# A change to a kernel

A Trainium2 kernel in raw Bass. Each change is traced through the code before it is run; then its result is given, and at the end why.

## The inputs

From the reference program:

~~~python
kernel_name = 'mk_decoder_postln_d2_seqx_r8_e9dd71'
~~~

The reference program's inputs, by name, type and shape:

~~~text
x: float32 [4, 256, 256]
ctx_1024: float32 [4, 256, 128]
fside_BxSx2_0: float32 [4, 256, 2]
L0_attn_Wq: float32 [256, 1024]
L0_attn_Wk: float32 [256, 1024]
L0_attn_Wv: float32 [256, 2048]
L0_attn_Wg: float32 [256, 2048]
L0_attn_Ws: float32 [256, 1024]
L0_attn_Wo: float32 [2048, 256]
L0_attn_g_norm_weight: float32 [128]
L0_xattn_in_proj_w: float32 [256, 128]
L0_xattn_conv_w: float32 [256, 4]
L0_xattn_conv_b: float32 [256]
L0_xattn_x_proj_w: float32 [40, 256]
L0_xattn_dt_proj_w: float32 [256, 8]
L0_xattn_dt_proj_b: float32 [256]
L0_xattn_A_log: float32 [256, 16]
L0_xattn_D: float32 [256]
L0_ffn_w_router: float32 [64, 256]
L0_ffn_wg: float32 [64, 256, 176]
L0_ffn_wv: float32 [64, 256, 176]
L0_ffn_wo: float32 [64, 176, 256]
L0_ffn_swg: float32 [256, 176]
L0_ffn_swv: float32 [256, 176]
L0_ffn_swo: float32 [176, 256]
L1_attn_wq: float32 [256, 256]
L1_attn_bq: float32 [256]
L1_attn_wk: float32 [256, 256]
L1_attn_bk: float32 [256]
L1_attn_wv: float32 [256, 256]
L1_attn_bv: float32 [256]
L1_attn_wo: float32 [256, 256]
L1_attn_bo: float32 [256]
L1_xattn_Wq: float32 [256, 256]
L1_xattn_Wkv: float32 [128, 512]
L1_xattn_Wout: float32 [256, 256]
L1_xattn_bout: float32 [256]
L1_ffn_c_fc: float32 [256, 1024]
L1_ffn_c_proj: float32 [256, 1024]
~~~

## The kernel

This version passes the check below. Parts that the changes do not touch are left out, as marked.

~~~python
import itertools
from contextlib import ExitStack
import numpy as np
import concourse.bass as bass
from concourse import mybir
F32 = mybir.dt.float32
BF16 = mybir.dt.bfloat16
ALU = mybir.AluOpType
ACT = mybir.ActivationFunctionType
AX = mybir.AxisListType
P = 128
B, T, D = 4, 256, 256
TOK = B * T
# ... lines 14 to 21 left out
ET = DI // P
XD = DR + 2 * DS
E, TOPK, F = 64, 6, 176
FH = F // 2
FP = 96
SC = E + 2
NJ = 4
OVER = TOK * TOPK // P
NBLK = E + OVER
COLS = NBLK + NJ
FIXED = E // NJ
RING = 2
# ... lines 34 to 115 left out
def build(nc, a, out):
    with ExitStack() as ctx:
        mem = [ctx]
        def sb(name, shape, dt=F32):
            return mem[-1].enter_context(nc.sbuf_tensor(name, shape, dt))
        def sem(name):
            return ctx.enter_context(nc.semaphore(name))
        ps = ctx.enter_context(nc.psum_tensor("ps", [P, 8, 512], F32))
# ... lines 124 to 126 left out
        ident = sb("ident", [P, P])
# ... lines 128 to 159 left out
        on = sb("on", [P, TILES * 2, DV])
# ... lines 161 to 199 left out
        aux = drive[:, 0:ET]
        aux2 = drive[:, ET:2 * ET]
        mem.pop()
        attn_mem.close()
        x_wkv = sb("x_wkv", [P, 2 * D])
        x_wq = sb("x_wq", [P, KD, D])
        x_wo = sb("x_wo", [P, KD, D])
        x_bo = sb("x_bo", [P, D])
        ident_bf = sb("ident_bf", [P, P], BF16)
        head_sel = sb("head_sel", [P, P])
        pos = sb("pos", [P, TILES, 2])
        ang = sb("ang", [P, TILES, 2, 4])
        turns = sb("turns", [P, TILES, 2, 4])
        cos_sin = sb("cos_sin", [P, TILES, 2, 4])
        x_v = sb("x_v", [P, TILES, D])
        k_st = sb("k_st", [P, TILES, XH, SLOT], BF16)
        moe_mem = ExitStack()
        mem.append(moe_mem)
        key_f32 = sb("key_f32", [P, TILES, D])
        U32 = mybir.dt.uint32
        w_router = sb("w_router", [P, KD, E])
        iota = sb("iota", [P, P])
        tok_id = sb("tok_id", [P, TILES])
        tri_bf = sb("tri_bf", [P, P], BF16)
        ones_bf = sb("ones_bf", [P, P], BF16)
        top_logit = sb("top_logit", [P, TILES])
        score_sum = sb("score_sum", [P, TILES])
        score = sb("score", [P, TILES, SC])
        score_rest = sb("score_rest", [P, TILES, SC])
        top8 = sb("top8", [P, TILES, 8])
        chosen = sb("chosen", [P, TILES, E])
        chosen_bf = sb("chosen_bf", [P, TILES, E], BF16)
        blocks = sb("blocks", [P, E])
        blk_end = sb("blk_end", [P, E])
        blk_row = sb("blk_row", [P, E])
        place = sb("place", [P, TILES, E])
        place8 = sb("place8", [P, TILES, 8])
        slot = sb("slot", [P, TILES, TOPK])
        slot_blk = sb("slot_blk", [P, TILES, TOPK])
        slot_row = sb("slot_row", [P, TILES, TOPK])
        late = sb("late", [P, E])
        blk_expert = sb("blk_expert", [P, 1])
        expert_row = sb("expert_row", [1, P], mybir.dt.int32)
        groups_f = sb("groups_f", [1, 1])
        groups = sb("groups", [1, 2], mybir.dt.int32)
        tok_of = sb("tok_of", [P, COLS], U32)
        tok_cur = sb("tok_cur", [P, NJ], U32)
        tok_code = sb("tok_code", [P, TILES, TOPK])
        spare = sb("spare", [P, COLS])
        row_of = sb("row_of", [P, COLS], U32)
        row_cur = sb("row_cur", [P, NJ], U32)
        row_last = sb("row_last", [P, NJ], U32)
        pick = sb("pick", [P, TOPK, E])
        pick_w = sb("pick_w", [P, TILES, TOPK])
        blk_base = sb("blk_base", [P, E])
        far_base = sb("far_base", [P, E])
        over_gap = sb("over_gap", [P, E])
        hot_mem = ExitStack()
        mem.append(hot_mem)
        row_hot = sb("row_hot", [P, 2, TOPK, P])
        blk_hot = sb("blk_hot", [P, 2, TOPK, COLS])
        code_f, tok_f = blk_hot[:, 0, 0], blk_hot[:, 0, 1]
        prob = row_hot[:].rearrange("p a k n -> p (a k n)")[:, 0:TILES * E].rearrange("p (t e) -> p t e", t=TILES)
        mem.pop()
        hot_mem.close()
        key_rot = sb("key_rot", [P, 2, 2, P])
        key_part = sb("key_part", [P, 3, TILES, D], BF16)
        yg = key_part[:].rearrange("p a b c -> p (a b c)").bitcast(F32).rearrange("p (n d) -> p n d", d=CHUNK * D)
        l_wq = sb("l_wq", [P, KD, D])
        l_wkv = sb("l_wkv", [P, KD, 2 * D])
        l_wo = sb("l_wo", [P, KD, D])
        l_bq = sb("l_bq", [P, 2, KD])
        l_bkv = sb("l_bkv", [P, 2 * D])
        l_bo = sb("l_bo", [P, D])
        head_mask = sb("head_mask", [P, KVW])
        loop_mem = ExitStack()
        mem.append(loop_mem)
        w_gv = sb("w_gv", [P, RING * NJ, KD, 2 * F])
        w_dn = sb("w_dn", [FP, RING * NJ, 2, D])
        y_out = sb("y_out", [P, 2, NJ, D])
# ... lines 280 to 286 stand in the diff
        y_sh = sb("y_sh", [P, TILES, D])
        mem.pop()
        loop_mem.close()
        lqT = sb("lqT", [P, KD, TOK])
        lq_low = sb("lq_low", [P, KD, 512])
        lk = sb("lk", [P, TILES, D])
        lv = sb("lv", [P, TILES, D])
        kv = sb("kv", [P, B * KD, KVW])
        l_den = sb("l_den", [P, TILES, KD, LB])
        l_out = sb("l_out", [P, TILES, D])
        lk_low = l_out
        mem.pop()
        moe_mem.close()
        last_mem = ExitStack()
        mem.append(last_mem)
        rot = sb("rot", [P, 2, 2, 512])
        q_rot = sb("q_rot", [P, TILES, D])
        q_st = sb("q_st", [P, TILES, XH, SLOT], BF16)
        v_cols = sb("v_cols", [P, 2, 2, 4, QUAD])
        att_raw = sb("att_raw", [P, RAW, 256])
        part = sb("part", [P, 3, TILES, D], BF16)
        row_max = sb("row_max", [P, XPAIRS * 16])
        shift = sb("shift", [P, 2, 3, 32], BF16)
        shT = sb("shT", [32, 2, 3 * P], BF16)
        probT = sb("probT", [P, 8, 2, 2 * P])
        x_den = sb("x_den", [P, 2, 256])
        f_cols = sb("f_cols", [P, 3, 2])
        f_sum, f_scale, f_inv = (f_cols[:, n] for n in range(3))
        q_in = sb("q_in", [P, KD, HF], BF16)
        q_out = sb("q_out", [P, KH, D], BF16)
        qsT = k_st[:].rearrange("p a b c -> p (a b c)").rearrange("p (n t) -> p n t", n=XPAIRS)
        row_max4 = row_max[:].rearrange("p (u h m) -> p u h m", u=HALVES, h=2)
        f_in = rot[:].rearrange("p a b c -> p (a b c)").rearrange("p (k n) -> p k n", k=KD)
        f_out = q_rot
        hid_int = rot[:].rearrange("p a b c -> p (a b c)").rearrange("p (t d) -> p t d", d=D)
        x_part = part[:].rearrange("p a b c -> p a (b c)").rearrange("p a (k n) -> p a k n", k=KD)
        hid_f = q_rot[:].rearrange("p a b -> p (a b)").rearrange("p (a b) -> p a b", a=2)
        hid_r = q_st[:].rearrange("p a b c -> p (a b c)").bitcast(F32)[:, 0:2 * HF].rearrange("p (a b) -> p a b", a=2)
        hid_q = hid_int.rearrange("p a b -> p (a b)").bitcast(BF16).rearrange("p (a b) -> p a b", a=4)
        f_max = sb("f_max", [P, 4])
        f_rmax = sb("f_rmax", [P, 4])
        f_back = sb("f_back", [P, 4])
        ksT = sb("ksT", [P, XPAIRS, TOK], BF16)
        mem.pop()
        last_mem.close()
        x_dram = nc.dram_tensor("x_dram", (TOK, D), F32).ap()
        y_dram = nc.dram_tensor("y_dram", (RANKS * TOK + 2 * NJ * P, D), F32).ap()
        shift_dram = nc.dram_tensor("shift_dram", (HALVES, 3, 32 * P), BF16).ap()
        x_dbl_dram = nc.dram_tensor("x_dbl_dram", (XD, TOK), F32).ap()
        x_loaded = sem("x_loaded")
        const_loaded = sem("const_loaded")
        const_set = sem("const_set")
        qks_loaded = sem("qks_loaded")
        vg_loaded = sem("vg_loaded")
        wo_loaded = sem("wo_loaded")
        proj_ready = sem("proj_ready")
        qk_copied = sem("qk_copied")
        s_clipped = sem("s_clipped")
        eT_ready = sem("eT_ready")
        zT_ready = sem("zT_ready")
        lnz_ready = sem("lnz_ready")
        scores_ready = sem("scores_ready")
        scores_masked = sem("scores_masked")
        e_turned = sem("e_turned")
        e_copied = sem("e_copied")
        okT_ready = sem("okT_ready")
        ok_turned = sem("ok_turned")
        zi_ready = sem("zi_ready")
        slots_ready = sem("slots_ready")
        slots_shifted = sem("slots_shifted")
        slots_exp = sem("slots_exp")
        tanh_ready = sem("tanh_ready")
        gate_ready = sem("gate_ready")
        w_turned = sem("w_turned")
        wT_copied = sem("wT_copied")
        read_ready = sem("read_ready")
        read_masked = sem("read_masked")
        o_ready = sem("o_ready")
        squares_ready = sem("squares_ready")
        squares_read = sem("squares_read")
# ... lines 367 to 411 left out
        gathered = [sem(f"gathered{j}") for j in range(NJ)]
        w_loaded = [sem(f"w_loaded{j}") for j in range(NJ)]
        y_stored = [sem(f"y_stored{j}") for j in range(NJ)]
        wkv_loaded = sem("wkv_loaded")
        xg_turned = sem("xg_turned")
# ... lines 417 to 481 left out
        def used_groups(engine):
            engine.wait_ge(route_vec, 6)
            return engine.value_load(groups[0:1, 0:1], min_val=FIXED + 1, max_val=NBLK // NJ)
        @block.sync
        def _(sp):
# ... lines 487 to 493 left out
            for dst, src in ((ident, "ident"), (tri, "tri"), (gn_half, "gnorm")):
# ... lines 495 to 545 left out
            def load_block(e, j, gv, dn):
                sp.dma_start(gv, a["w_gv"][bass.ds(e, 1)].rearrange("a p k n -> (a p) k n")).then_inc(w_loaded[j], 16)
                sp.dma_start(dn, a["w_dn"][bass.ds(e, 1)].rearrange("a p k n -> (a p) k n")).then_inc(w_loaded[j], 16)
            for r in range(RING):
                for j in range(NJ):
                    if r:
                        sp.wait_ge(w_loaded[j], 32 * r)
                    load_block(r * NJ + j, j, w_gv[:, r * NJ + j], w_dn[:, r * NJ + j])
            sp.wait_ge(normed, 16)
            sp.dma_start(x_dram.rearrange("(t p) d -> p t d", p=P), xres[:]).then_inc(x_stored, 16)
# ... lines 556 to 561 left out
            with sp.Fori(0, FIXED // RING - 1) as d:
                for r in range(RING):
                    for j in range(NJ):
                        sp.wait_ge(down_copied, at(d * RING + r, NJ, j + 1) + TILES)
                        sp.sem_inc(load_due, 1)
                        sp.wait_ge(w_loaded[j], at(d, 32 * RING, 32 * (r + RING)))
                        sp.sem_inc(load_due, 1)
                        load_block(d * (RING * NJ) + ((r + RING) * NJ + j), j, w_gv[:, r * NJ + j], w_dn[:, r * NJ + j])
            sp.wait_ge(route_act, 3)
            used = used_groups(sp)
            with sp.Fori(FIXED, used) as i:
                for j in range(NJ):
                    e = sp.value_load(expert_row[0:1, bass.ds(i * NJ + (j - E), 1)], min_val=0, max_val=E - 1)
                    buf = bass.ds((i & 1) * NJ + j, 1)
                    sp.wait_ge(down_copied, at(i - RING, NJ, j + 1) + TILES)
# ... lines 577 to 579 left out
                    load_block(e, j, w_gv[:, buf].rearrange("p a k n -> p (a k) n"),
                               w_dn[:, buf].rearrange("p a k n -> p (a k) n"))
# ... lines 582 to 584 left out
            for j in range(NJ):
                sp.wait_ge(y_stored[j], at(used, 16, 0))
# ... lines 587 to 613 left out
        def _(pe):
# ... lines 615 to 661 left out
            def step(i, last_pair):
# ... lines 663 to 665 left out
                for n in range(2):
                    for t in range(4):
                        c = (4 * n + t) * P
                        last = nc.tensor.transpose(ps[:, X + n, t * P:(t + 1) * P], eT[:, c:c + P], ident[:])
# ... lines 670 to 701 left out
                for n in range(2):
                    for t in range(4):
                        c = (4 * n + t) * P
                        last = nc.tensor.transpose(ps[:, X + n, t * P:(t + 1) * P], okT[:, c:c + P], ident[:])
# ... lines 706 to 711 left out
                for n in range(2):
                    for t in range(4):
                        r = 4 * n + t
                        last = nc.tensor.transpose(ps[:, Y + n, t * P:(t + 1) * P],
                                                   slot_exp[:, 2 * r:2 * r + 2, :].rearrange("p a b -> p (a b)"), ident[:])
# ... lines 717 to 747 left out
                def turn(b):
# ... lines 749 to 751 left out
                    for h in range(2):
                        for t in range(2):
                            last = nc.tensor.transpose(ps[:, AB + b % 2, (2 * h + t) * P:(2 * h + t + 1) * P],
                                                       on[:, 2 * (2 * b + t) + h, :], ident[:])
# ... lines 756 to 787 left out
            for i in range(PAIRS):
                step(i, i == PAIRS - 1)
            pe.wait_ge(wkv_loaded, 16)
            pe.wait_ge(oT_copied, B * PAIRS)
            def project_keys(tiles):
                for t in tiles:
                    if t >= 4:
                        pe.wait_ge(xv_copied, t - 3)
                    mm(bank(t % 4), ctxT[:, t * P:(t + 1) * P], x_wkv[:], start=True, stop=True).then_inc(xproj_ready, 1)
            project_keys(range(TILES))
            def turn_x(n):
                for b in range(B):
                    pe.wait_ge(normed, 8 * n + 2 * b + 2)
                    for k in range(KD):
                        for t in range(2):
                            last = nc.tensor.transpose(ps[:, b, k * 256 + t * P:k * 256 + (t + 1) * P],
                                                       xres[:, 2 * b + t, k * P:(k + 1) * P], ident[:])
                    last.then_inc(x_turned, 1)
            for b in range(B):
                pe.wait_ge(y_gated, b + 1)
                for t in range(2):
                    mm(ps[:, X + b, t * 256:t * 256 + 256], ident[:], xres[:, 2 * b + t, :], start=True, stop=False)
                    for e in range(ET):
                        last = mm(ps[:, X + b, t * 256 + e * P:t * 256 + (e + 1) * P], v[:, 2 * b + e, t * P:(t + 1) * P],
                                  ident[:], start=False, stop=(e == ET - 1))
                last.then_inc(y_turned, 1)
            pe.wait_ge(xv_copied, TILES)
            turn_x(1)
            pe.wait_ge(moe_consts, 96)
            for t in range(TILES):
                if t % 2 == 0:
                    pe.wait_ge(xT_copied, t // 2 + 1)
                for k in range(KD):
                    last = mm(ps[:, X, t * E:(t + 1) * E], xT[:, k, t * P:(t + 1) * P], w_router[:, k, :],
                              start=(k == 0), stop=(k == KD - 1))
            last.then_inc(route_mm, 1)
            def gate_up(j, x_of, w):
                for k in range(KD):
                    last = mm(ps[:, j, 0:2 * F], x_of(k), w(k), start=(k == 0), stop=(k == KD - 1))
                last.then_inc(gv_ready, 1)
            def turn_hid(n, j, bk):
                pe.wait_ge(hid_ready, n + 1)
                for f in range(2):
                    last = nc.tensor.transpose(ps[0:FH, bk, f * P:(f + 1) * P], hid[:, j, f * FH:(f + 1) * FH], ident[:])
                last.then_inc(hid_turned, 1)
            def down(n, j, bk, w):
                pe.wait_ge(hidT_copied, n + 1)
                for f in range(2):
                    last = mm(ps[:, bk, 256:512], hidT[:, j, f * P:(f + 1) * P], w(f), start=(f == 0), stop=(f == 1))
                last.then_inc(down_ready, 1)
            def shared_up(tiles):
                for t in tiles:
                    if t >= NJ:
                        pe.wait_ge(down_copied, t - NJ + 1)
                    gate_up(t % NJ, lambda k: xT[:, k, t * P:(t + 1) * P], lambda k: sh_gv[:, k, :])
            def shared_down(tiles):
                for t in tiles:
                    turn_hid(t, t % NJ, t % NJ)
                for t in tiles:
                    down(t, t % NJ, t % NJ, lambda f: sh_dn[:, f, :])
            pe.wait_ge(layer_loaded, 128)
            shared_up(range(NJ))
            pe.wait_ge(route_vec, 2)
            pe.wait_ge(pool_set, 6)
            for t in range(TILES):
                for q in range(t + 1):
                    last = mm(ps[:, X + 1, t * E:(t + 1) * E], ones_bf[:] if q < t else tri_bf[:], chosen_bf[:, q, :],
                              start=(q == 0), stop=(q == t))
            for t in range(TILES):
                last = mm(ps[:, Y, 0:E], ones_bf[:], chosen_bf[:, t, :], start=(t == 0), stop=(t == TILES - 1))
            last.then_inc(route_mm, 1)
            shared_down(range(NJ))
            shared_up(range(NJ, TILES))
            for n in range(TILES * TOPK):
                t, k = n // TOPK, n % TOPK
                pe.wait_ge(hot_scaled, n + 1)
                last = mm(ps[:, Y + 1, 0:COLS], row_hot[:, t % 2, k, :], blk_hot[:, t % 2, k, :], start=(n == 0),
                          stop=(n == TILES * TOPK - 1))
                if k == TOPK - 1:
                    last.then_inc(hot_used, 1)
# ... lines 868 to 879 stand in the diff
                    pe.wait_ge(down_copied, at(i, NJ, j + 1) + TILES - NJ)
                    gate_up(2 * j + 1, lambda k: xgT[:, j, k * P:(k + 1) * P], lambda k: gv(j, k))
                def turn_up(j):
                    turn_hid(i * NJ + (j + TILES), j, 2 * j + 1)
                for j in range(NJ):
                    up_g(j)
                    if j >= 2:
# ... lines 887 to 905 stand in the diff
            pe.wait_ge(down_copied, at(used, NJ, 0) + TILES)
            pe.wait_ge(xgT_copied, at(used, NJ, NJ))
            def turn_key(n, bk):
                for t in range(TILES):
                    last = nc.tensor.transpose(bank(bk).bitcast(BF16)[:, t * P:(t + 1) * P],
                                               k_st[:, t, 2 * n:2 * n + 2, :].rearrange("p a b -> p (a b)"), ident_bf[:])
                last.then_inc(heads_turned, 1)
            pe.wait_ge(stacked, 6)
            for n in range(EARLY_KEYS):
                if n >= 8 and n % 2 == 0:
                    pe.wait_ge(ksT_copied, (n - 8) // 2 + 1)
                elif n >= 8:
                    pe.wait_ge(keys_moved, (n - 9) // 2 + 1)
                turn_key(n, n % 8)
            pe.wait_ge(ksT_copied, EARLY_KEYS // 2)
            pe.wait_ge(keys_moved, EARLY_KEYS // 2)
            def turn_added(b):
                pe.wait_ge(normed, 16 + 2 * b + 2)
                if b:
                    pe.wait_ge(xT_copied, 4 * TURN["x2"] + b)
                for k in range(KD):
                    for t in range(2):
                        last = nc.tensor.transpose(ps[:, 0, k * 256 + t * P:k * 256 + (t + 1) * P],
                                                   xres[:, 2 * b + t, k * P:(k + 1) * P], ident[:])
                last.then_inc(x_turned, 1)
            def project_q(b):
                c = slice((b % 2) * 256, (b % 2) * 256 + 256)
                for m in range(KD):
                    for k in range(KD):
                        last = mm(ps[:, 4 + 2 * m + b // 2, c], l_wq[:, k, m * P:(m + 1) * P],
                                  xT[:, k, b * 256:(b + 1) * 256], start=(k == 0), stop=(k == KD - 1))
                    last.then_inc(lproj_ready, 1)
            def project_kv(t):
                pe.wait_ge(xT_copied, 4 * TURN["x2"] + t // 2 + 1)
                if t >= 2:
                    pe.wait_ge(lkv_added, 2 * (t - 2) + 2)
                for k in range(KD):
                    last = mm(bank(1 + t % 2), xT[:, k, t * P:(t + 1) * P], l_wkv[:, k, :], start=(k == 0), stop=(k == KD - 1))
                last.then_inc(lproj_ready, 1)
            def keys_values(b):
                pe.wait_ge(k_done, 2 * b + 2)
                if b:
                    pe.wait_ge(kv_masked, LINEAR_VEC["kv", b - 1])
                for m in range(KD):
                    c, o = slice(m * P, (m + 1) * P), 256 * m
                    for t in range(2):
                        mm(ps[:, 3, o:o + P], lk[:, 2 * b + t, c], lv[:, 2 * b + t, c], start=(t == 0), stop=(t == 1))
                    for t in range(2):
                        last = mm(ps[:, 3, o + P:o + KVW], lk[:, 2 * b + t, c], ones[:, 0:LB], start=(t == 0), stop=(t == 1))
                last.then_inc(kv_ready, 1)
            def read_state(t):
                b = t // 2
                pe.wait_ge(elu_done, 2 * b + 2)
                pe.wait_ge(kv_masked, LINEAR_VEC["kv", b])
                if t < 2:
                    pe.wait_ge(elu_split, 8)
                elif t < 4:
                    pe.wait_ge(kv_masked, LINEAR_VEC["read", t - 2])
                elif t > 4:
                    pe.wait_ge(kv_masked, LINEAR_VEC["read", t - 3])
                for m in range(KD):
                    last = mm(ps[:, READ_BANK[t], m * KVW:(m + 1) * KVW], lqT[:, m, t * P:(t + 1) * P], kv[:, KD * b + m, :],
                              start=True, stop=True)
                last.then_inc(kv_ready, 1)
            def turn_batch(src, b, bk):
                for k in range(KD):
                    for t in range(2):
                        last = nc.tensor.transpose(ps[:, bk, k * 256 + t * P:k * 256 + (t + 1) * P],
                                                   src[:, 2 * b + t, k * P:(k + 1) * P], ident[:])
                last.then_inc(x_turned, 1)
            def turn_read(b):
                pe.wait_ge(kv_masked, LINEAR_VEC["read", 2 * b + 1])
                if b < 2:
                    pe.wait_ge(elu_split, 16)
                else:
                    pe.wait_ge(xT_copied, 4 * TURN["att0"] + b - 1)
                turn_batch(l_out, b, 5 + 2 * (b % 2))
            def mix_read(b):
                pe.wait_ge(xT_copied, 4 * TURN["att0"] + b + 1)
                for t in (2 * b, 2 * b + 1):
# ... lines 986 to 1160 left out
            def turn_last(b):
                pe.wait_ge(normed, 32 + 2 * b + 2)
                for k in range(KD):
                    for t in range(2):
                        last = nc.tensor.transpose(ps[:, 4 + b, k * 256 + t * P:k * 256 + (t + 1) * P],
                                                   xres[:, 2 * b + t, k * P:(k + 1) * P], ident[:])
# ... lines 1167 to 1201 left out
                              start=(k == 0), stop=(k == KH - 1))
                if half != 0:
                    last.then_inc(f_out_ready, 1)
            turn_last(0)
            pe.wait_ge(unit_free, len(UNITS))
            project_att(1, x_wo, range(4, TILES))
            turn_last(1)
            pe.wait_ge(ternary, 4)
            up(0)
            turn_last(2)
            up(1)
            turn_last(3)
            for t in range(TILES - 1):
                turn_h(t)
                if t + 2 < TILES:
                    up(t + 2)
                down_f(t)
            for half in range(2):
                turn_h(TILES - 1, half)
            for half in range(2):
                down_f(TILES - 1, half)
        @block.gpsimd
        def _(pool):
            nc.gpsimd.memset(x_pad[:, :, :, 0:DC - 1], 0.0).then_inc(pool_set, 1)
            G = nc.gpsimd
            pool.wait_ge(scan_consts, 48)
            for e in range(ET):
                pool.wait_ge(u_ready, e + 1)
                G.tensor_scalar(y[:, e], u[:, e], s_cols[:, e, DC + 2:DC + 3], None, ALU.mult).then_inc(pool_set, 1)
            pool.wait_ge(pool_set, 3)
            def drive_of(m):
                n, e = m // 2, m % 2
                pool.wait_ge(b_loaded[n % 2], 16 * (n // 2 + 1))
                if m >= LEADS:
                    pool.wait_ge(scanned, m - LEADS + 1)
                G.tensor_tensor(drive_buf(m), du[:, e], b_row[:, n % 2], ALU.mult).then_inc(drive_ready, 1)
            def read_of(m, last_scan):
                n, e = m // 2, m % 2
                pool.wait_ge(c_loaded[n % 2], 16 * (n // 2 + 1))
                pool.wait_ge(scanned, last_scan + 1)
                G.tensor_tensor(state_of(m), state_of(m), c_row[:, n % 2], ALU.mult).then_inc(read_out, 1)
                pool.wait_ge(read_out, m + 1)
                if m >= 2:
                    pool.wait_ge(y_added, m - 1)
                G.tensor_tensor(y[:, e], y[:, e], state_of(m), ALU.add).then_inc(y_added, 1)
            def read_and_drive(reads, drives, behind):
                for k in range(max(len(reads), len(drives))):
                    for m in reads[k:k + 1]:
                        read_of(m, max(m, *behind))
                    for m in drives[k:k + 1]:
                        drive_of(m)
            for e in range(ET):
                pool.wait_ge(softplus_step, 4 + 2 * e)
                G.tensor_tensor(du[:, e], delta[:, e], u[:, e], ALU.mult).then_inc(pool_set, 1)
            pool.wait_ge(pool_set, 3 + ET)
            for i in range(1, PAIRS):
                read_and_drive(early_reads(i), early_drives(i), (0, *units_at((i, "front"))))
                read_and_drive(units_at((i, "masks")), units_at((i + 1, "front")), (0, *units_at((i, "masks2"))))
                if i < PAIRS - 1:
                    pool.wait_ge(zT_ready, i + 2)
                read_and_drive(units_at((i, "masks2")), [], (0, 0))
            read_and_drive(early_reads(PAIRS), [], (0, 0))
            pool.wait_ge(y_turned, 4)
            G.memset(ones_bf[:], 1.0).then_inc(pool_set, 1)
            G.memset(k_st[:, :, :, SHIFT:SHIFT + 3], 1.0).then_inc(pool_set, 1)
            G.memset(k_st[:, :, :, SHIFT + 3:SLOT], 0.0).then_inc(pool_set, 1)
            pool.wait_ge(layer_loaded, 128)
            pi = float(np.pi)
            for half, freq in enumerate((1.0, 0.01)):
                for n in range(2):
                    out = ang[:, :, n, half::2]
                    G.tensor_scalar(out, pos[:], freq, (0.5 * pi, 0.0)[n], ALU.mult, ALU.add).then_inc(angle, 1)
            pool.wait_ge(angle, 4)
            G.tensor_scalar(turns[:], ang[:], 0.5 / pi, ROUND, ALU.mult, ALU.add).then_inc(angle, 1)
            pool.wait_ge(angle, 5)
            G.tensor_scalar(turns[:], turns[:], -ROUND, -2.0 * pi, ALU.add, ALU.mult).then_inc(angle, 1)
            pool.wait_ge(angle, 6)
            G.tensor_tensor(ang[:], ang[:], turns[:], ALU.add).then_inc(angle, 1)
            pool.wait_ge(angle, 7)
            in_pi = 3.1415925
# ... lines 1282 to 1299 stand in the diff
                        pool.wait_ge(down_copied, NJ * (i - 1) + j + 1 + TILES)
                        scatter(i % 2, j, row_of[:, NJ * (i - 1) + j:NJ * (i - 1) + j + 1])
            used = used_groups(pool)
            with pool.Fori(FIXED, used) as i:
                for j in range(NJ):
                    pool.wait_ge(gathered[j], at(i, 16, 16))
                    pool.sem_inc(gather_due, 1)
                    pool.wait_ge(y_stored[j], at(i, 16, -16))
                    pool.sem_inc(gather_due, 1)
                G.tensor_copy(tok_cur[:], tok_of[:, bass.ds(i * NJ + NJ, NJ)]).then_inc(tok_picked, 1)
                pool.wait_ge(tok_picked, at(i, 1, 1 - FIXED))
                pool.sem_inc(gather_due, 1)
                G.tensor_copy(row_cur[:], row_of[:, bass.ds(i * NJ - NJ, NJ)]).then_inc(row_picked, 1)
                pool.wait_ge(row_picked, at(i, 1, 1 - FIXED))
                for j in range(NJ):
# ... lines 1315 to 1321 stand in the diff
            G.tensor_copy(row_last[:], row_of[:, bass.ds(used * NJ - NJ, NJ)]).then_inc(last_picked, 1)
            pool.wait_ge(last_picked, 1)
            for j in range(NJ):
                pool.wait_ge(down_copied, at(used, NJ, j + 1 - NJ + TILES))
                pool.sem_inc(gather_due, 1)
                scatter(0, j, row_last[:, j:j + 1])
            def add_bias(bias):
                for b in range(B):
                    r = xres[:, 2 * b:2 * b + 2, :]
                    G.tensor_tensor(r, r, bias[:].unsqueeze(1).to_broadcast([P, 2, D]), ALU.add).then_inc(bias_added, 1)
            pool.wait_ge(x_turned, 4 * TURN["x2"] + 4)
            pool.wait_ge(elu_done, 8)
            add_bias(l_bo)
            G.memset(q_st[:, 0:6, :, SHIFT:SLOT], 0.0).then_inc(pool_set, 1)
            pool.wait_ge(bias_added, B)
            pool.wait_ge(attended, TILES)
            G.memset(v_cols[:], 0.0).then_inc(pool_set, 1)
            G.memset(q_st[:, 6:8, :, SHIFT:SLOT], 0.0).then_inc(pool_set, 1)
            pool.wait_ge(pool_set, 11)
            for s in range(2):
                den = QUAD // 2 + XD_H * s
                G.memset(v_cols[:, s, :, :, den:den + XD_H], 1.0).then_inc(pool_set, 1)
            pool.wait_ge(x_turned, 4 * TURN["x3"] + 4)
            pool.wait_ge(stacked, 14)
            add_bias(x_bo)
            pool.wait_ge(xv_copied, TILES)
            pool.wait_ge(pool_set, 13)
            def place_v(s):
                b, half, first = s % STEPS // 2, s % 2, s // STEPS * (GH * XD_H) + 4 * XD_H * (s % 2)
                pool.wait_ge(pv_ready, s + 1)
                G.tensor_copy(v_cols[:, half, :, :, XD_H * half:XD_H * (half + 1)],
                              x_v[:, 2 * b:2 * b + 2, first:first + 4 * XD_H].rearrange("p t (h d) -> p t h d", h=4)
                              ).then_inc(v_placed, 1)
            def split_shift(u):
                c, parts, n = slice(32 * u, 32 * (u + 1)), shift[:, u % 2], 5 * u
                pool.wait_ge(unit_free, UNIT["rows", 8 * u + 7] + 1)
                if u >= 2:
                    pool.wait_ge(unit_ready, UNIT["shift", u - 2] + 1)
                G.tensor_scalar(parts[:, 0], row_max[:, c], -1.0, None, ALU.mult).then_inc(shift_split, 1)
                pool.wait_ge(shift_split, n + 1)
                G.tensor_tensor(row_max[:, c], row_max[:, c], parts[:, 0], ALU.add).then_inc(shift_split, 1)
                pool.wait_ge(shift_split, n + 2)
                G.tensor_scalar(parts[:, 1], row_max[:, c], -1.0, None, ALU.mult).then_inc(shift_split, 1)
                pool.wait_ge(shift_split, n + 3)
                G.tensor_tensor(row_max[:, c], row_max[:, c], parts[:, 1], ALU.add).then_inc(shift_split, 1)
                pool.wait_ge(shift_split, n + 4)
                G.tensor_scalar(parts[:, 2], row_max[:, c], -1.0, None, ALU.mult).then_inc(shift_split, 1)
            for s in range(XGROUPS * STEPS):
                place_v(s)
                if s == 1:
                    split_shift(0)
                    split_shift(1)
                elif s >= 4 and s % 4 == 0 and s // 4 + 1 < HALVES:
                    split_shift(s // 4 + 1)
            def back_of(t):
                c = slice(t % 4, t % 4 + 1)
                pool.wait_ge(h_max, 2 * t + 2)
                G.tensor_scalar(f_back[:, c], f_max[:, c], f_scale[:, 1:2], 1.0 / 255, ALU.mult,
                                ALU.mult).then_inc(out_normed, 1)
            def norm_out(t):
                pool.wait_ge(ln_scale, 2 * (14 + t) + 2)
                G.tensor_scalar(xres[:, t, :], xres[:, t, :], moments[:, t, 0:1], ln_rstd[:, t:t + 1], ALU.subtract,
                                ALU.mult).then_inc(out_normed, 1)
            for t in range(TILES):
                back_of(t)
                if t >= 2:
                    norm_out(t - 2)
            norm_out(TILES - 2)
        @block.scalar
        def _(act):
            def f(out, in_, func, **kw):
                return nc.scalar.activation(out, in_, func, **kw)
            def copy_qk(i, pieces):
                for n in pieces:
                    act.wait_ge(proj_ready, at(i, 14, n + 1))
                    dst = (qT, kT)[n // 2]
                    f(dst[:, (n % 2) * 512:(n % 2) * 512 + 512], bank(PJ + n % 2), ACT.Copy).then_inc(qk_copied, 1)
            def exp_slots(i):
                for n in range(2):
                    act.wait_ge(s_clipped, at(i, 2, n + 1))
# ... lines 1402 to 1568 left out
            def hidT_of(n, j, bk):
                act.wait_ge(hid_turned, n + 1)
                f(hidT[:, j, :], ps[0:FH, bk, 0:2 * P], ACT.Copy).then_inc(hidT_copied, 1)
# ... lines 1572 to 1595 left out
            def xgT_of(i, j, first):
                act.wait_ge(xg_turned, at(i, NJ, j + 1))
# ... lines 1598 to 1600 left out
            def group(i, side=None):
                for j in range(NJ):
                    g_tanh_of(i * NJ + (j + TILES), j, 2 * j + 1)
                    if side and j == 1:
                        side(0)
                    if j >= 2:
                        hidT_of(i * NJ + (j - 2 + TILES), j - 2, 2 * (j - 2) + 1)
                for j in range(NJ):
                    if j + 2 < NJ:
                        hidT_of(i * NJ + (j + 2 + TILES), j + 2, 2 * (j + 2) + 1)
                    xgT_of(i + 1, j, False)
                    if side and j:
                        side(j)
# ... lines 1614 to 1632 left out
            for i in range(FIXED):
                if i in (8, 10, 12):
                    group(i, lambda q: cast_key(i // 2 - 4, q))
                elif i > 12:
                    group(i, lambda q: stack_key(i - 10, q))
                else:
                    group(i)
            with act.Fori(FIXED, used_groups(act)) as i:
                group(i)
# ... lines 1642 to 1823 left out
        def _(dve):
# ... lines 1825 to 2048 left out
            def per_tile(col, n):
                return col.unsqueeze(2).to_broadcast([P, TILES, n])
# ... lines 2051 to 2110 left out
            V.tensor_scalar(tok_of[:], tok_f, -ROUND, None, ALU.add).then_inc(route_vec, 1)
# ... lines 2112 to 2116 left out
            V.tensor_scalar(groups[:, 0:1], groups_f[:], float(FIXED), None, ALU.add).then_inc(route_vec, 1)
# ... lines 2118 to 2153 left out
            def group(i, half=None, side=None):
                for j in range(NJ):
                    hidden(i * NJ + (j + TILES), j, 2 * j + 1)
                for j in range(NJ):
                    if side:
                        side(j)
                    dve.wait_ge(down_ready, i * NJ + (j + TILES + 1))
                    if half is None:
                        dve.wait_ge(y_stored[j], at(i, 16, 0))
                    elif i > 1:
                        dve.wait_ge(y_stored[j], at(i, 16, -16))
                    V.tensor_scalar(y_out[:, half or 0, j, :], ps[:, 2 * j + 1, 256:512], 0.5, None, ALU.mult).then_inc(down_copied, 1)
# ... lines 2166 to 2188 left out
            for i in range(TILES):
                group(i, (i + 1) % 2)
                rotate_key(i)
            for i in range(TILES, FIXED):
                group(i, (i + 1) % 2, lambda q: side_work(i, q))
            with dve.Fori(FIXED, used_groups(dve)) as i:
                group(i)
# ... lines 2196 to 2460 left out
def host_layout(inp):
# ... lines 2462 to 2468 left out
    col = {n: g["L0_xattn_" + n].reshape(ET, P, -1) for n in ("conv_w", "conv_b", "dt_proj_b", "D", "A_log")}
    out = dict(
# ... lines 2471 to 2474 left out
        ident=np.eye(P, dtype=np.float32), tri=np.concatenate([t, np.ones((P, P), np.float32), t], 1),
        ctxT=g["ctx_1024"].reshape(TOK, CTX).T, w_in=g["L0_xattn_in_proj_w"].T, xp_w=kp(g["L0_xattn_x_proj_w"].T),
        dt_w=g["L0_xattn_dt_proj_w"].T,
        s_cols=np.concatenate([col[n] for n in ("conv_w", "conv_b", "dt_proj_b", "D")], 2).transpose(1, 0, 2),
        a_log=col["A_log"].transpose(1, 0, 2),
    )
    def ffn(gate, value, down):
        lead = gate.shape[:-2]
        gv = np.concatenate([gate, value], -1).reshape(*lead, KD, P, 2 * F)
        return np.moveaxis(gv, -3, -2), np.moveaxis(down.reshape(*lead, 2, FH, D), -3, -2)
    out["w_router"] = kp(g["L0_ffn_w_router"].T)
    out["w_gv"], rows = ffn(g["L0_ffn_wg"], g["L0_ffn_wv"], g["L0_ffn_wo"])
    out["w_dn"] = np.concatenate([rows, np.zeros((E, FP - FH, 2, D), np.float32)], 1)
# ... lines 2488 to 2503 left out
    for quad, half, s, d in itertools.product(range(4), range(2), range(2), range(XD_H)):
# ... lines 2505 to 2522 left out
~~~

## The check

Each version is built for the chip and then run in the instruction-level simulator with its race detector on. The run must end, and the outputs must be finite and agree with the reference within bounds. A version can fail by a data race, a semaphore race, a deadlock, NaN or inf, wrong values, a read of memory that it has not written, or a refusal by the build. The simulator fills memory that was never written with NaN and refuses most reads of bytes that still belong to an earlier tile.

## Change 1, to the kernel above

~~~diff
--- before.py
+++ after.py
@@ -280,7 +280,7 @@
         g_th = sb("g_th", [P, NJ, F])
         hid = sb("hid", [P, NJ, F])
         hidT = sb("hidT", [FH, NJ, 2 * P])
-        xg = sb("xg", [P, NJ, D])
+        xg = sb("xg", [P, 2, NJ, D])
         xgT = sb("xgT", [P, NJ, KD * P])
         sh_gv = sb("sh_gv", [P, KD, 2 * F])
         sh_dn = sb("sh_dn", [FH, 2, D])
@@ -868,12 +868,12 @@
             pe.wait_ge(route_vec, 4)
             nc.tensor.transpose(ps[0:1, Y, 0:P], blk_expert[:], ident[:]).then_inc(route_mm, 1)
             shared_down(range(NJ, TILES))
-            def turn_g(i, j):
+            def turn_g(i, j, half):
                 pe.wait_ge(gathered[j], at(i, 16, 16))
                 for k in range(KD):
-                    last = nc.tensor.transpose(ps[:, 2 * j, k * P:(k + 1) * P], xg[:, j, k * P:(k + 1) * P], ident[:])
+                    last = nc.tensor.transpose(ps[:, 2 * j, k * P:(k + 1) * P], xg[:, half, j, k * P:(k + 1) * P], ident[:])
                 last.then_inc(xg_turned, 1)
-            def group(i, gv, dn):
+            def group(i, half, gv, dn):
                 def up_g(j):
                     pe.wait_ge(xgT_copied, at(i, NJ, j + 1))
                     pe.wait_ge(w_loaded[j], at(i, 32, 32))
@@ -887,19 +887,19 @@
                         turn_up(j - 2)
                 for j in range(NJ):
                     down(i * NJ + (j + TILES), j, 2 * j + 1, lambda f: dn(j, f))
-                    turn_g(i + 1, j)
+                    turn_g(i + 1, j, half)
                     if j + 2 < NJ:
                         turn_up(j + 2)
             pe.wait_ge(down_copied, TILES)
             pe.wait_ge(route_act, 3)
             for j in range(NJ):
-                turn_g(0, j)
+                turn_g(0, j, 0)
             with pe.Fori(0, FIXED // RING) as d:
                 for r in range(RING):
-                    group(d * RING + r, lambda j, k: w_gv[:, r * NJ + j, k, :], lambda j, f: w_dn[0:FH, r * NJ + j, f, :])
+                    group(d * RING + r, (r + 1) % 2, lambda j, k: w_gv[:, r * NJ + j, k, :], lambda j, f: w_dn[0:FH, r * NJ + j, f, :])
             used = used_groups(pe)
             with pe.Fori(FIXED, used) as i:
-                group(i, lambda j, k: w_gv[:, bass.ds((i & 1) * NJ + j, 1), k, :].rearrange("p a n -> p (a n)"),
+                group(i, 0, lambda j, k: w_gv[:, bass.ds((i & 1) * NJ + j, 1), k, :].rearrange("p a n -> p (a n)"),
                       lambda j, f: w_dn[0:FH, bass.ds((i & 1) * NJ + j, 1), f, :].rearrange("p a n -> p (a n)"))
             def copy_x_wait(n):
                 pe.wait_ge(xT_copied, 4 * TURN[f"x{n}"] + 4)
@@ -1282,18 +1282,20 @@
             G.tensor_scalar(ang[:], ang[:], in_pi, -in_pi, ALU.min, ALU.max).then_inc(angle, 1)
             pool.wait_ge(route_vec, 5)
             pool.wait_ge(x_stored, 16)
-            def gather(j, col):
-                G.indirect_dma_start(xg[:, j, :], None, x_dram, bass.IndirectOffsetOnAxis(ap=col, axis=0)
+            def gather(half, j, col):
+                G.indirect_dma_start(xg[:, half, j, :], None, x_dram, bass.IndirectOffsetOnAxis(ap=col, axis=0)
                                      ).then_inc(gathered[j], 16)
             def scatter(half, j, col):
                 G.indirect_dma_start(y_dram, bass.IndirectOffsetOnAxis(ap=col, axis=0), y_out[:, half, j, :], None
                                      ).then_inc(y_stored[j], 16)
-            for j in range(NJ):
-                gather(j, tok_of[:, j:j + 1])
+            for i in range(2):
+                for j in range(NJ):
+                    gather(i, j, tok_of[:, NJ * i + j:NJ * i + j + 1])
             for i in range(FIXED):
                 for j in range(NJ):
-                    pool.wait_ge(xg_turned, NJ * i + j + 1)
-                    gather(j, tok_of[:, NJ * (i + 1) + j:NJ * (i + 1) + j + 1])
+                    if i < FIXED - 1:
+                        pool.wait_ge(xg_turned, NJ * i + j + 1)
+                        gather(i % 2, j, tok_of[:, NJ * (i + 2) + j:NJ * (i + 2) + j + 1])
                     if i == 1 and j == 0:
                         pool.wait_ge(rows_placed, 1)
                     if i:
@@ -1315,7 +1317,7 @@
                     pool.sem_inc(gather_due, 1)
                     pool.wait_ge(xg_turned, at(i, NJ, j + 1))
                     pool.sem_inc(gather_due, 1)
-                    gather(j, tok_cur[:, j:j + 1])
+                    gather(0, j, tok_cur[:, j:j + 1])
                     pool.wait_ge(down_copied, at(i, NJ, j + 1 - NJ + TILES))
                     pool.sem_inc(gather_due, 1)
                     scatter(0, j, row_cur[:, j:j + 1])
~~~

### Trace

1. The hunks, in order.
- Hunk 1: `xg` grows from `[P, NJ, D]` to `[P, 2, NJ, D]` fp32, in `loop_mem`.
- Hunk 2: `turn_g` takes `half` and transposes `xg[:, half, j, ...]` into PSUM bank `2 * j`. The wait `gathered[j] >= at(i, 16, 16)` stays. `group` gains `half`.
- Hunk 3: `turn_g(i + 1, j, half)`; the prologue uses half 0; the fixed loop passes `(r + 1) % 2`; the dynamic loop passes 0.
- Hunk 4: `gather` takes `half`. The prologue gathers groups 0 and 1. Trip i of the fixed loop gathers group i + 2 into half `i % 2` for i < FIXED - 1, after `xg_turned >= NJ * i + j + 1`.
- Hunk 5: the dynamic gather writes half 0.
Constants: NJ = 4, E = 64, FIXED = 16, RING = 2, OVER = 1024 * 6 / 128 = 48, NBLK = 112, COLS = 116. The definition of `at` is left out; its uses read as `i * step + offset`.

2. Space. `xg` grows from 4 * 256 * 4 = 4096 bytes to 8192 bytes per partition. Many allocations are left out, so the total cannot be formed. The printed `loop_mem` tiles come to w_gv 22528, w_dn 16384, y_out 8192, g_th and hid 5632, hidT 4096, xg 8192, xgT 4096, sh_gv 2816, sh_dn 2048, y_sh 8192, which is 82176 bytes. The printed `last_mem` tiles, allocated after `moe_mem.close()`, are also large. The printed lines give no ground for a refusal here.

3. Do the halves agree between Pool and PE? Pool writes group 0 to half 0, group 1 to half 1, and group i + 2 to half i % 2. PE reads group 0 from half 0. In `group(d * RING + r)` it reads group 2d + r + 1 from half (r + 1) % 2.
- d = 0, r = 0: group 1, half 1.
- d = 0, r = 1: group 2, half 0.
- d = 3, r = 0: group 7, half 1, written on trip i = 5 into half 1.
- d = 7, r = 1: group 16, half 0, written on trip i = 14 into half 0.
In the dynamic loop trip i gathers group i + 1 from `tok_cur` into half 0, and PE reads half 0. The parity matches throughout.

4. Indices and gather counts. The largest fixed column is 4 * 16 + 3 = 67, inside COLS = 116. The number of gathers per j before the dynamic loop was 1 + 16 = 17 and is now 2 + 15 = 17. The dynamic wait `gathered[j] >= at(i, 16, 16)` at i = 16 asks for 272 = 17 * 16, the total of all gathers so far. The final counts stand, so no wait is left short of its target.

5. Does a gather overwrite a half that PE still reads? `xg_turned` gains one per `turn_g`, so group g, slot j brings it to 4g + j + 1. The gather of group i + 2 waits for 4i + j + 1, the transpose of group i, slot j, which is the previous reader of that half. The increment rides on the last transpose, and the Trainium skill, "TensorE: Matmul & The Clock Gate", states that matmuls finish in program order. On trip i = 15 the wait is dropped together with the gather. The dynamic gather at i = 16 waits `xg_turned >= at(16, NJ, j + 1)` = 65 + j, the transpose of group 16 from half 0. The write-after-read hazard is closed in both loops.

6. Is there a cycle? The prologue gathers wait only on `route_vec` and `x_stored`. PE's prologue needs `gathered[j] >= 16`. Pool's trip i waits on the transpose of group i and on `down_copied` of group i - 1. Both come from PE's `group(i - 1)`, which needs the gather of group i, issued on trip i - 2. DVE's `y_stored[j] >= at(i, 16, -16)` needs the scatter of group i - 2, issued on Pool's trip i - 1. Every dependency points to an earlier trip, so the loops advance.

7. The read-after-write wait on `gathered[j]`. Before the change the gather of group i + 1 was issued only after `xg_turned` showed group i transposed, and that transpose came after PE's wait on `gathered[j]`. One DMA at a time was in flight per semaphore, so each threshold could be met only by one set of increments.
The new prologue runs:
`for i in range(2): for j in range(NJ): gather(i, j, ...)`
The order is (0,0), (0,1), (0,2), (0,3), (1,0), and so on, with no wait among them. Gather (0,0) and gather (1,0) both add 16 to `gathered[0]`. PE's first wait is `pe.wait_ge(gathered[0], at(0, 16, 16))`, a threshold of 16.
Can increments from the group 1 gather meet that threshold? The Trainium skill, "DMA: Bandwidth & Descriptors", states that each of the 16 DMA engines adds its own 1, that nothing orders DMAs across the engines, and that with two DMAs in flight on one semaphore the later one's early completions can fill the count before the earlier one has landed. It asks for one semaphore per in-flight slot. Here a mix such as 10 from group 0 and 6 from group 1 reaches 16. No printed line makes gather (1, j) wait for `gathered[j] >= 16`. The SP queue shows the guard this kernel uses for the same situation, `sp.wait_ge(w_loaded[j], 32 * r)`, and the new prologue lacks a counterpart. The wait at 16 is ambiguous.

8. The steady loop repeats the fault. On trip 0 the gather of group 2, slot j waits for `xg_turned >= j + 1`. That implies only that PE passed `gathered[j] >= 16`, not 32. Group 1 may still be in flight when group 2 is issued, so PE's wait at 32 in `turn_g(1, j, 1)` can be met by either. On trip 7 group 9 is issued knowing only 128, while PE next waits at 144 for group 8. On trip 14 group 16 overlaps group 15 at threshold 256. Only the dynamic loop returns to a single gather in flight.

9. What follows from the ambiguous wait. If it passes early, the transpose reads `xg[:, 0, j]` while the DMA is writing it, which is a data race or a read of unwritten bytes. That consequence depends on timing. The cause is the wait itself, and it is present on every schedule.

10. Weighing. Parity, column ranges, final counts, write-after-read order and progress all close on printed lines, and space shows no sign of failure. The fault that remains is two gathers in flight on each `gathered[j]`, first met in the prologue at threshold 16 on `gathered[0]`. The data race on `xg` is secondary to it. The race detector is expected to report a semaphore race on `gathered[j]`.

Verdict before the run: it fails with a semaphore race (chance of passing: 7 in 100).

### Result

The version failed with a semaphore race.

~~~text
SemaphoreRace: PE (I-2656) waits for semaphore $178 gathered0 >= 16, which can be met by Pool (I-5386) (incremented it to 16) and also by Pool (I-5398) (incremented it to 32): on hardware the wait may pass after either.
~~~

## Trying a fix

Steps 7 and 8 found this fault. The PE wait in the message is `turn_g(0, 0, 0)` at 16; the two Pool increments, to 16 and to 32, are prologue gathers (0,0) and (1,0). Each later gather must be issued only after the previous one on its `gathered[j]` has landed.

~~~diff
--- before.py
+++ after.py
@@ -1291,4 +1291,6 @@
             for i in range(2):
                 for j in range(NJ):
+                    if i:
+                        pool.wait_ge(gathered[j], 16 * i)
                     gather(i, j, tok_of[:, NJ * i + j:NJ * i + j + 1])
             for i in range(FIXED):
@@ -1296,4 +1298,5 @@
                     if i < FIXED - 1:
                         pool.wait_ge(xg_turned, NJ * i + j + 1)
+                        pool.wait_ge(gathered[j], 16 * (i + 2))
                         gather(i % 2, j, tok_of[:, NJ * (i + 2) + j:NJ * (i + 2) + j + 1])
                     if i == 1 and j == 0:
~~~

Before the gather of group g, Pool now waits for 16 * g, the full total of the earlier gathers, so its increments come after those that any lower PE threshold counts. The DMAs waited for are already issued, so no cycle arises. Both halves and the early issue ahead of the previous group's transpose remain, and the total stays 272. The risks are left-out allocations and a fault on `y_stored` hidden by this one; neither has printed evidence of having been brought in by the change. Chance of passing: 82 in 100.

The patched version failed with a semaphore race.

~~~text
SemaphoreRace: DVE (I-9630) waits for semaphore $186 y_stored0 >= 16, which can be met by Pool (I-5441) (incremented it to 16) and also by Pool (I-5477) (incremented it to 32): on hardware the wait may pass after either.
~~~

### A second try, on top of the first

The `gathered` fault is gone; another that it hid now shows. DVE in group 2, slot 0 waits `y_stored[0] >= 16`, meaning the scatter of group 0 from Pool's trip 1. The scatter of group 1 on trip 2 waits only for `down_copied >= 13` and may be in flight too. Originally, gathers issued after the trip 1 scatter on the same queue fed group 2, so its `down_ready` likely implied that the scatter had landed. Change 1's `gather(i % 2, ...)` line gathers group 3 there, while group 2 was gathered on trip 0, so that cover is lost. Each fixed scatter of group i - 1 must wait for 16 * (i - 1), on every j. The dynamic loop already waits this way before its scatters.

~~~diff
--- before.py
+++ after.py
@@ -1304,4 +1304,6 @@
                     if i:
                         pool.wait_ge(down_copied, NJ * (i - 1) + j + 1 + TILES)
+                        if i > 1:
+                            pool.wait_ge(y_stored[j], 16 * (i - 1))
                         scatter(i % 2, j, row_of[:, NJ * (i - 1) + j:NJ * (i - 1) + j + 1])
             used = used_groups(pool)
~~~

Before trip i, slot j scatters group i - 1, exactly i - 1 scatters are on `y_stored[j]`, and the new wait asks for all of them. DVE's thresholds of 16 * (i - 1) therefore count only landed increments. The dynamic loop starts at 240, which fits. The scatters waited for are already issued, so no cycle forms, and no count or space changes. What remains is some other order that the earlier gathers had supplied to left-out code, which looks unlikely. Chance of passing: 88 in 100.

The patched version passed the check.

The run confirms both orders together: each gather, and each fixed scatter, follows the previous one on its semaphore. It was not run on a chip. The patch cures both faults, and gives up two gathers in flight per slot. Try 1's forecast says "neither has printed evidence of having been brought in by the change"; in fact, the printed hunk moves the gathers relative to the scatters. Try 2's account of the original cover was marked likely and no run tested it. Both tries say that each later DMA must wait for the previous one to land; that is one sufficient order, and a separate semaphore per half with its own thresholds is another way to separate two gathers in flight.

## Why change 1 failed

The deciding rule is in the Trainium skill, "DMA: Bandwidth & Descriptors": each of 16 engines adds 1, so with two DMAs in flight on one semaphore the later one can fill the count early. In the passing kernel the wait on `xg_turned` before each later gather kept one gather in flight per semaphore.

The scatters fall under the same rule. An increment that a wait did not count is safe when it is ordered after that wait, and also when it is ordered after the increments that the wait counted; it races only when it is ordered after neither. The fixed scatters had no such wait of their own. The same page says that a semaphore increment lands only after every earlier write from its engine. Later gathers, whose completion DVE's wait depended on, therefore likely showed that the counted scatter had landed. Gathering a group further ahead took those gathers away.

Results on a chip could be wrong: that page reports stale partitions on trn2 in this pattern, so PE could transpose an unfinished `xg[:, 0, j]`.

The trace in hindsight. Step 7 decided the first fault, with the right semaphore and threshold. Step 8's loop overlap (32, 144, 256) recounts correctly; the patched version closes it with the `16 * (i + 2)` wait.

Step 6 closes progress only. It names DVE's wait at `at(i, 16, -16)` but does not ask which scatters can meet it. Its "Both come from PE's `group(i - 1)`" is loose: DVE increments `down_copied`, after PE's `down`.

Step 10 goes too far in calling the gathers "the fault that remains": the run after the first try showed a second one on `y_stored`. No step compared the place of the gathers among the scatters before and after the change.

Step 1 guessed `at` from its uses; the threshold 16 fits. Step 2 rested on left-out allocations; the build settles space.

To carry over. When a change deepens DMA prefetch onto a second buffer half but keeps one semaphore per slot index, check for each wait on that semaphore that every increment it does not count is ordered after the wait or after the increments it counts. Issuing each new DMA only after the previous one has reached its full count is one way to do this. A wait on the buffer's reader may now refer to a DMA two back. Check the other DMAs on the same queue too: moving a load earlier can remove an order that its completion gave to a store.
